# A change to a kernel

A Trainium2 kernel in Tile. Each change is traced through the code before it is run; then its result is given, and at the end why.

## The inputs

From the reference program:

~~~python
kernel_name = 'mk_macaron_d1_jaxref_r8_4bf8b1'
~~~

The reference program's inputs, by name, type and shape:

~~~text
L0_attn_x: float32 [4, 512, 256]
L0_attn_Wq: float32 [256, 256]
L0_attn_bq: float32 [256]
L0_attn_Wk: float32 [256, 256]
L0_attn_bk: float32 [256]
L0_attn_Wv: float32 [256, 256]
L0_attn_bv: float32 [256]
L0_attn_Wo: float32 [256, 256]
L0_attn_bo: float32 [256]
L0_ffn_Wg: float32 [8, 256, 256]
L0_ffn_Wu: float32 [8, 256, 256]
L0_ffn_Wd: float32 [8, 256, 256]
L0_ffn_Wr: float32 [256, 8]
L0_ffn_temperature: float32 [1]
~~~

## The kernel

This version passes the check below.

~~~python
import math
from contextlib import ExitStack
from types import SimpleNamespace
import concourse.bass as bass
import concourse.tile as tile
from concourse import mybir
from concourse.bass import IndirectOffsetOnAxis
from concourse._compat import with_exitstack
F32 = mybir.dt.float32
F16 = mybir.dt.float16
BF16 = mybir.dt.bfloat16
I32 = mybir.dt.int32
AF = mybir.ActivationFunctionType
ALU = mybir.AluOpType
AX = mybir.AxisListType
PSUM = bass.MemoryType.PSUM
DRAM = bass.MemoryType.DRAM
P = 128
B, T, D = 4, 512, 256
NT = T // P
E = 8
H, HD = 16, 16
CAP = 256
XS = 64.0
WS = 64.0
HS = 64.0
QS = 16.0
VS = 16.0
MS = QS * QS
MSHIFT = 28.0
RW = 1024.0
CENTER = 1.0 / math.e
LOWER = 0.5 - math.log(4.0 / 3.0)
UPPER = 0.5
PRI = 100
LEAD = 6
EPS = 1e-5
TINY = 1e-8
class Kern:
    def __init__(self, ctx, tc, ins, out):
        self.tc, self.nc, self.ins, self.out = tc, tc.nc, ins, out
        pool = lambda name, bufs, **kw: ctx.enter_context(tc.tile_pool(name=name, bufs=bufs, **kw))
        self.const = pool("const", 1)
        self.dram = pool("dram", 1, space=DRAM)
        self.s1 = pool("s1", 1)
        self.s2 = pool("s2", 2)
        self.s3 = pool("s3", 3)
        self.s4 = pool("s4", 8)
        self.sX = pool("sX", 3)
        self.sP = pool("sP", 8)
        self.p_gu = pool("p_gu", 3, space=PSUM)
        self.p_s = pool("p_s", 3, space=PSUM)
        self.p_av = pool("p_av", 1, space=PSUM)
        self.p_m = pool("p_m", 1, space=PSUM)
    def mark(self, label):
        pass
    def constants(self):
        nc, c = self.nc, self.const
        ones = c.tile([P, P], F16, name="ones")
        nc.gpsimd.memset(ones, 1.0)
        self.ones = ones
        ident = c.tile([P, P], F16, name="ident")
        nc.gpsimd.affine_select(ident, ones, pattern=[[1, P]], compare_op=ALU.is_equal, fill=0.0, base=0, channel_multiplier=-1)
        self.ident = ident
        ones32 = c.tile([P, P], F32, name="ones32")
        nc.gpsimd.memset(ones32, 1.0)
        ident32 = c.tile([P, P], F32, name="ident32")
        nc.gpsimd.affine_select(ident32, ones32, pattern=[[1, P]], compare_op=ALU.is_equal, fill=0.0, base=0, channel_multiplier=-1)
        self.ident32 = ident32
        tri = c.tile([P, P], F16, name="tri")
        nc.gpsimd.affine_select(tri, ones, pattern=[[1, P]], compare_op=ALU.is_gt, fill=0.0, base=0, channel_multiplier=-1)
        self.tri = tri
        causal = c.tile([P, T], BF16, name="causal")
        nc.gpsimd.memset(causal, 0.0)
        nc.gpsimd.affine_select(causal[:, T - P:T], causal[:, T - P:T], pattern=[[-1, P]], compare_op=ALU.is_ge, fill=-1e30, base=0, channel_multiplier=1)
        self.causal = causal
        maskt = c.tile([P, P], BF16, name="maskt")
        nc.gpsimd.memset(maskt, 0.0)
        nc.gpsimd.affine_select(maskt, maskt, pattern=[[1, P]], compare_op=ALU.is_ge, fill=-1e30, base=0, channel_multiplier=-1)
        self.maskt = maskt
        identb = c.tile([P, P], BF16, name="identb")
        nc.vector.tensor_copy(identb, ident)
        self.identb = identb
        iota = c.tile([P, P, E], F16, name="iota")
        nc.gpsimd.iota(iota, pattern=[[1, P], [0, E]], base=0, channel_multiplier=0, allow_small_or_imprecise_dtypes=True)
        self.iota = iota
        tok = c.tile([P, NT], F32, name="tok")
        nc.gpsimd.iota(tok, pattern=[[P, NT]], base=0, channel_multiplier=1, allow_small_or_imprecise_dtypes=True)
        self.tok = tok
        code = c.tile([P, E], F32, name="code")
        nc.gpsimd.iota(code, pattern=[[-1, E]], base=E, channel_multiplier=0, allow_small_or_imprecise_dtypes=True)
        self.code = code
        zero = c.tile([P, D], F32, name="zero")
        nc.gpsimd.memset(zero, 0.0)
        self.zero = zero
        zrow = c.tile([P, T], F16, name="zrow")
        nc.gpsimd.memset(zrow, 0.0)
        cmax = c.tile([P, E], F32, name="cmax")
        nc.gpsimd.memset(cmax, 0.0)
        self.cmax = cmax
        self.qst, self.kst = [], []
        krow = c.tile([2, 4, T], F16, name="krow")
        nc.gpsimd.memset(krow, MS)
        self.qlo = []
        for i in range(3):
            lo = self.dram.tile([8, 2 * HD, T], F16, name=f"qlo{i}")
            nc.sync.dma_start(lo[:, HD:2 * HD], zrow)
            self.qlo.append(lo)
            q = c.tile([P, 4, T], F16, name=f"qst{i}")
            k = c.tile([P, 4, T], F16, name=f"kst{i}")
            nc.gpsimd.memset(q, 0.0)
            nc.gpsimd.memset(k, 0.0)
            for j in range(2):
                nc.sync.dma_start(k[64 * j + 48:64 * j + 50], krow)
            self.qst.append(q)
            self.kst.append(k)
        self.vx = []
        for i in range(2):
            v = c.tile([P, NT * H * 17 + 15], F32, name=f"vx{i}")
            nc.gpsimd.memset(v, 1.0)
            self.vx.append(v)
    def split(self, w32, wt, scale):
        nc = self.nc
        nc.scalar.activation(wt[:, :, 0], w32, AF.Copy, scale=scale)
        nc.vector.scalar_tensor_tensor(wt[:, :, 1], w32, scale, wt[:, :, 0], op0=ALU.mult, op1=ALU.subtract)
    def load_split(self, src, name, n=D):
        w32 = self.s2.tile([P, 2, n], F32, name="f32_" + str(n))
        self.nc.sync.dma_start(w32, src.rearrange("(c p) f -> p c f", p=P))
        wt = self.const.tile([P, 2, 2, n], F16, name=name)
        self.split(w32, wt, WS)
        return wt
    def small_weights(self):
        nc, c = self.nc, self.const
        self.wr = self.load_split(self.ins["Wr"], "wr", E)
        tmp = c.tile([P, 1], F32, name="tmpr")
        nc.sync.dma_start(tmp, self.ins["temperature"].partition_broadcast(P))
        invt = c.tile([P, 1], F32, name="invt")
        nc.vector.reciprocal(invt, tmp)
        ht = c.tile([P, 1], F32, name="ht")
        nc.vector.tensor_scalar(ht, invt, 0.5 / (XS * WS), None, ALU.mult)
        self.ht = ht
    def attn_weights(self):
        nc, c = self.nc, self.const
        self.wq = self.load_split(self.ins["WqT"], "wq")
        self.wk = self.load_split(self.ins["WkT"], "wk")
        self.wv = self.load_split(self.ins["WvT"], "wv")
        self.wo = self.load_split(self.ins["WoT"], "wo")
        for n in ("bq", "bk"):
            b_ = c.tile([P, 2], F32, name=n + "0")
            nc.sync.dma_start(b_, self.ins[n].rearrange("(c p) -> p c", p=P))
            bs = c.tile([P, 2], F32, name=n + "s")
            nc.vector.tensor_scalar(bs, b_, QS, None, ALU.mult)
            setattr(self, n, bs)
        bv = c.tile([P, D], F32, name="bv")
        nc.sync.dma_start(bv, self.ins["bv"].partition_broadcast(P))
        nc.vector.tensor_scalar(bv, bv, VS, None, ALU.mult)
        self.bv = bv
        bo = c.tile([P, D], F32, name="bo")
        nc.sync.dma_start(bo, self.ins["bo"].partition_broadcast(P))
        self.bo = bo
    def ffn_weights(self, e):
        if e == 0:
            self.wg, self.wu, self.wd = [], [], []
        self.wg.append(self.load_split(self.ins["Wg"][e], f"wg{e}"))
        self.wu.append(self.load_split(self.ins["Wu"][e], f"wu{e}"))
        self.wd.append(self.load_split(self.ins["Wd"][e], f"wd{e}"))
    def layer_norm(self, x, pk):
        nc, s = self.nc, self.s2
        st = s.tile([P, NT, 6], F32, name="st")
        mv = s.tile([P, NT, 2], F32, name="mv")
        for t in range(NT):
            nc.vector.bn_stats(st[:, t, :], x[:, t, :])
        for t in range(NT):
            nc.vector.bn_aggr(mv[:, t, :], st[:, t, :])
        v = s.tile([P, NT], F32, name="ve")
        nc.vector.tensor_scalar(v, mv[:, :, 1], EPS, None, ALU.add)
        i0 = s.tile([P, NT], I32, name="i0")
        nc.vector.tensor_scalar(i0, v.bitcast(I32), 1, None, ALU.arith_shift_right)
        y = s.tile([P, NT], F32, name="y0")
        nc.vector.tensor_scalar(y.bitcast(I32), i0, -1.0, float(0x5F3759DF), ALU.mult, ALU.add)
        for i in range(3):
            a = s.tile([P, NT], F32, name="nwa")
            nc.vector.tensor_tensor(a, y, y, ALU.mult)
            b = s.tile([P, NT], F32, name="nwb")
            nc.vector.scalar_tensor_tensor(b, a, -0.5, v, op0=ALU.mult, op1=ALU.mult)
            y2 = s.tile([P, NT], F32, name="nwy")
            nc.vector.scalar_tensor_tensor(y2, b, 1.5, y, op0=ALU.add, op1=ALU.mult)
            y = y2
        rs = s.tile([P, NT], F32, name="rs")
        nc.vector.tensor_scalar(rs, y, XS, None, ALU.mult)
        nb = s.tile([P, NT], F32, name="nb")
        nc.vector.scalar_tensor_tensor(nb, mv[:, :, 0], -1.0, rs, op0=ALU.mult, op1=ALU.mult)
        xs = x
        for t in range(NT):
            nc.scalar.activation(xs[:, t, :], x[:, t, :], AF.Identity, scale=rs[:, t:t + 1], bias=nb[:, t:t + 1])
        nc.scalar.copy(pk[:, :, 0:D], xs)
        nc.vector.tensor_tensor(pk[:, :, D:2 * D], xs, pk[:, :, 0:D], ALU.subtract)
    def transposed(self, pk, name):
        xt = self.s1.tile([P, NT, 4, P], F16, name=name)
        self.nc.sync.dma_start_transpose(xt.rearrange("p t c s -> p (t c) s"), pk.rearrange("p t f -> p (t f)"))
        return xt
    def routing(self, xt, nj):
        nc, s = self.nc, self.s1
        G = [P, NT, E]
        def tl(name, shape=G, dt=F32):
            return s.tile(list(shape), dt, name=name)
        def bc(a):
            return a.unsqueeze(2).to_broadcast(G)
        lg = self.p_m.tile(G, F32, name="tp")
        for t in range(NT):
            n = 0
            for (pa, pb) in ((0, 0), (0, 1), (1, 0)):
                for c in range(2):
                    nc.tensor.matmul(lg[:, t, :], xt[:, t, 2 * pa + c, :], self.wr[:, c, pb, :], start=n == 0, stop=n == 5)
                    n += 1
        th = tl("rth")
        nc.scalar.activation(th, lg, AF.Tanh, scale=self.ht)
        inh = tl("inh")
        nc.vector.tensor_scalar(inh, th, 0.5, 0.5, ALU.mult, ALU.add)
        d0 = tl("d0")
        nc.vector.tensor_scalar(d0, inh, CENTER, None, ALU.subtract)
        dist = tl("dist")
        nc.vector.scalar_tensor_tensor(dist, d0, -1.0, d0, op0=ALU.mult, op1=ALU.max)
        ew = tl("ew")
        nc.scalar.activation(ew, dist, AF.Exp, scale=-1.0 / 0.1)
        fb = tl("fb")
        nc.scalar.activation(fb, dist, AF.Exp, scale=-1.0 / 0.3)
        z = tl("z")
        nc.vector.tensor_scalar(z, inh, LOWER, None, ALU.is_ge)
        zz = tl("zz")
        nc.vector.scalar_tensor_tensor(zz, inh, UPPER, z, op0=ALU.is_le, op1=ALU.mult)
        w = tl("w")
        nc.vector.tensor_tensor(w, ew, zz, ALU.mult)
        R = [P, NT]
        wsum = tl("wsum", R)
        nc.vector.tensor_reduce(wsum, w, AX.X, ALU.add)
        none = tl("none", R)
        nc.vector.tensor_scalar(none, wsum, TINY, None, ALU.is_lt)
        code = self.code.unsqueeze(1).to_broadcast(G)
        sel = []
        cur = fb
        for i in range(2):
            m = tl(f"m{i}", R)
            nc.vector.tensor_reduce(m, cur, AX.X, ALU.max)
            eq = tl(f"eq{i}")
            nc.vector.tensor_tensor(eq, cur, bc(m), ALU.is_equal)
            key = tl(f"key{i}")
            nc.vector.tensor_tensor(key, eq, code, ALU.mult)
            km = tl(f"km{i}", R)
            nc.vector.tensor_reduce(km, key, AX.X, ALU.max)
            se = tl(f"sel{i}")
            nc.vector.tensor_tensor(se, key, bc(km), ALU.is_equal)
            sel.append(se)
            if i == 0:
                cur = tl("fb2")
                nc.vector.scalar_tensor_tensor(cur, se, -2.0, fb, op0=ALU.mult, op1=ALU.add)
        mask = tl("mask")
        nc.vector.tensor_tensor(mask, sel[0], sel[1], ALU.add)
        fw = tl("fw")
        nc.vector.tensor_tensor(fw, fb, mask, ALU.mult)
        fs = tl("fs", R)
        nc.vector.tensor_reduce(fs, fw, AX.X, ALU.add)
        fs2 = tl("fs2", R)
        nc.vector.tensor_scalar(fs2, fs, TINY, None, ALU.max)
        fr = tl("fr", R)
        nc.vector.reciprocal(fr, fs2)
        fn = tl("fn", R)
        nc.vector.tensor_tensor(fn, fr, none, ALU.mult)
        fw2 = tl("fw2")
        nc.vector.tensor_tensor(fw2, fw, bc(fn), ALU.mult)
        wz = tl("wz")
        nc.vector.tensor_tensor(wz, w, bc(none), ALU.mult)
        wk = tl("wk_")
        nc.vector.tensor_tensor(wk, w, wz, ALU.subtract)
        wc = tl("wc")
        nc.vector.tensor_tensor(wc, wk, fw2, ALU.add)
        ws = tl("ws", R)
        nc.vector.tensor_reduce(ws, wc, AX.X, ALU.add)
        ws2 = tl("ws2", R)
        nc.vector.tensor_scalar(ws2, ws, TINY, 1.0 / RW, ALU.max, ALU.mult)
        wr = tl("wr_", R)
        nc.vector.reciprocal(wr, ws2)
        wn = tl("wn")
        nc.vector.tensor_tensor(wn, wc, bc(wr), ALU.mult)
        act = tl("act", G, F16)
        nc.vector.tensor_scalar(act, wn, 0.0, None, ALU.is_gt)
        vals = tl("vals", [P, NT, E, 3], F16)
        nc.vector.tensor_copy(vals[:, :, :, 0], bc(self.tok))
        nc.vector.tensor_copy(vals[:, :, :, 1], wn)
        nc.vector.tensor_tensor(vals[:, :, :, 2], wn, vals[:, :, :, 1], ALU.subtract)
        cnt = self.p_m.tile([P, NT + 1, E], F32, name="tp")
        nc.tensor.matmul(cnt[:, 0:NT, :], self.tri, act, start=True, stop=False)
        for k in range(1, NT):
            nc.tensor.matmul(cnt[:, k:NT, :], self.ones, act[:, 0:NT - k, :], start=False, stop=k == NT - 1)
        for t in range(NT):
            nc.tensor.matmul(cnt[:, NT, :], self.ones, act[:, t, :], start=t == 0, stop=t == NT - 1)
        tot = tl("tot", [P, E])
        nc.vector.tensor_copy(tot, cnt[:, NT, :])
        if nj == 2:
            nc.vector.tensor_tensor(self.cmax, self.cmax, tot, ALU.max)
        a = tl("pa")
        nc.vector.tensor_tensor(a, bc(self.tok), cnt[:, 0:NT, :], ALU.subtract)
        a2 = tl("pa2")
        nc.vector.tensor_tensor(a2, a, tot.unsqueeze(1).to_broadcast(G), ALU.add)
        b2 = tl("pb2")
        nc.vector.scalar_tensor_tensor(b2, a2, -1.0, cnt[:, 0:NT, :], op0=ALU.mult, op1=ALU.add)
        b3 = tl("pb3")
        nc.vector.tensor_tensor(b3, b2, act, ALU.mult)
        pos = tl("pos")
        nc.vector.tensor_tensor(pos, b3, a2, ALU.add)
        ge = [None]
        pm = pos
        for k in range(1, nj + 1 if nj < 4 else nj):
            g = tl(f"ge{k}")
            nc.vector.tensor_scalar(g, pos, float(k * P), None, ALU.is_ge)
            ge.append(g)
            if k < nj:
                q = tl(f"pm{k}")
                nc.vector.scalar_tensor_tensor(q, g, -float(P), pm, op0=ALU.mult, op1=ALU.add)
                pm = q
        rhs = tl("rhs", [P, NT, E, nj, 3], F16)
        for j in range(nj):
            mj = tl(f"mj{j}", G, F16)
            if j == 0:
                nc.vector.tensor_scalar(mj, pos, float(P), None, ALU.is_lt)
            elif j == 3:
                nc.vector.tensor_copy(mj, ge[3])
            else:
                nc.vector.tensor_tensor(mj, ge[j], ge[j + 1], ALU.subtract)
            nc.vector.tensor_tensor(rhs[:, :, :, j, :], vals, mj.unsqueeze(3).to_broadcast([P, NT, E, 3]), ALU.mult)
        pmh = tl("pmh", G, F16)
        nc.vector.tensor_copy(pmh, pm)
        lst = self.p_m.tile([P, E, nj, 3], F32, name="tp")
        for t in range(NT):
            oh = self.s2.tile([P, P, E], F16, name="oh")
            nc.vector.tensor_tensor(oh, self.iota, pmh[:, t].unsqueeze(1).to_broadcast([P, P, E]), ALU.is_equal)
            for e in range(E):
                nc.tensor.matmul(lst[:, e], oh[:, :, e], rhs[:, t, e], start=t == 0 and e == 0, stop=t == NT - 1, skip_group_check=True)
        ls = tl("ls", [P, E, nj, 3])
        nc.vector.tensor_copy(ls, lst)
        idx = self.s4.tile([P, E, nj], I32, name="idx")
        nc.vector.tensor_copy(idx, ls[:, :, :, 0])
        wv = tl("wv_", [P, E, nj])
        nc.vector.tensor_tensor(wv, ls[:, :, :, 1], ls[:, :, :, 2], ALU.add)
        wsl = self.s4.tile([P, E, nj], F32, name="wsl")
        nc.vector.tensor_scalar(wsl, wv, 0.5 / (RW * HS * WS), None, ALU.mult)
        return idx, wsl
    def gather(self, x):
        nc = self.nc
        x.xg = self.s3.tile([P, 2, 2 * D], F16, name="xg")
        for j in range(2):
            nc.gpsimd.indirect_dma_start(
                out=x.xg[:, j, :], out_offset=None, in_=x.rows[:, :],
                in_offset=IndirectOffsetOnAxis(ap=x.idx[:, x.e, x.j0 + j:x.j0 + j + 1], axis=0),
                bounds_check=T - 1, oob_is_err=True)
    def front(self, x):
        x.xe = self.s3.tile([P, 2, 4, P], F16, name="xe")
        self.nc.sync.dma_start_transpose(x.xe.rearrange("p j c s -> p (j c) s"), x.xg.rearrange("p j f -> p (j f)"))
    def mid(self, x):
        nc = self.nc
        e, xe = x.e, x.xe
        gu = []
        for wt in (self.wg[e], self.wu[e]):
            ps = self.p_gu.tile([P, 2, 2 * P], F32, name="gu")
            gu.append(ps)
            for f in range(2):
                n = 0
                for c in range(2):
                    for (pw, px) in ((0, 0), (0, 1), (1, 0)):
                        nc.tensor.matmul(ps[:, f, :], wt[:, c, pw, f * P:(f + 1) * P], xe[:, :, 2 * px + c, :], start=n == 0, stop=n == 5)
                        n += 1
        with self.tc.high_priority(PRI):
            th = self.s2.tile([P, 2, 2 * P], F32, name="th")
            nc.scalar.activation(th, gu[0], AF.Tanh, scale=0.5 / (XS * WS))
            nc.vector.scalar_tensor_tensor(th, th, 1.0, gu[0], op0=ALU.add, op1=ALU.mult)
            h32 = th
            nc.vector.scalar_tensor_tensor(h32, th, HS / (2.0 * XS * XS * WS * WS), gu[1], op0=ALU.mult, op1=ALU.mult)
            x.hh = self.s2.tile([P, 2, 2, 2 * P], F16, name="hh")
            nc.scalar.copy(x.hh[:, 0], h32)
            nc.vector.tensor_tensor(x.hh[:, 1], h32, x.hh[:, 0], ALU.subtract)
    def back(self, x):
        nc = self.nc
        e, hh = x.e, x.hh
        y = self.p_gu.tile([P, 2, D], F32, name="gu")
        for j in range(2):
            n = 0
            for f in range(2):
                for (ph, pw) in ((0, 0), (0, 1), (1, 0)):
                    nc.tensor.matmul(y[:, j, :], hh[:, ph, f, j * P:(j + 1) * P], self.wd[e][:, f, pw, :], start=n == 0, stop=n == 5)
                    n += 1
        with self.tc.high_priority(PRI):
            ys = self.s2.tile([P, 2, D], F32, name="ys")
            for j in range(2):
                nc.scalar.activation(ys[:, j, :], y[:, j, :], AF.Copy, scale=x.wsl[:, e, x.j0 + j:x.j0 + j + 1])
            for j in range(2):
                nc.gpsimd.indirect_dma_start(
                    out=x.acc[j][:, :], out_offset=IndirectOffsetOnAxis(ap=x.idx[:, e, x.j0 + j:x.j0 + j + 1], axis=0),
                    in_=ys[:, j, :], in_offset=None, bounds_check=T - 1, oob_is_err=True, compute_op=ALU.add)
    def rows3(self, a):
        return a.rearrange("(t p) d -> p t d", p=P)
    def ffn_prep(self, x, src, rows, acc, nj):
        nc = self.nc
        nc.sync.dma_start(self.rows3(acc[0]), src)
        nc.sync.dma_start(self.rows3(acc[1]), self.zero.unsqueeze(1).to_broadcast([P, NT, D]))
        pk = self.s2.tile([P, NT, 2 * D], F16, name="pk")
        self.layer_norm(x, pk)
        xt = self.transposed(pk, "xt")
        nc.sync.dma_start(self.rows3(rows), pk)
        return self.routing(xt, nj)
    def sum_acc(self, acc):
        nc = self.nc
        xa = self.sX.tile([P, NT, D], F32, name="x4")
        nc.sync.dma_start(xa, self.rows3(acc[0]))
        nc.gpsimd.dma_start(xa, self.rows3(acc[1]), accum_op=ALU.add)
        return xa
    def attn_steps(self, b, acc, then):
        nc = self.nc
        st = {}
        def start():
            self.mark(f"A{b}.start")
            x1 = self.sum_acc(acc)
            pk = self.s2.tile([P, NT, 2 * D], F16, name="pk")
            self.layer_norm(x1, pk)
            st["xt"] = self.transposed(pk, "xta")
        def values(u):
            self.mark(f"A{b}.v{u}")
            xt, vx = st["xt"], self.vx[b % 2]
            ps = self.p_s.tile([P, 2, D], F32, name="ps")
            for k in range(2):
                t = 2 * u + k
                n = 0
                for (pa, pb) in ((0, 0), (0, 1), (1, 0)):
                    for c in range(2):
                        nc.tensor.matmul(ps[:, k, :], xt[:, t, 2 * pa + c, :], self.wv[:, c, pb, :], start=n == 0, stop=n == 5)
                        n += 1
            heads = lambda a: a.rearrange("p k (h d) -> p k h d", d=HD)
            vs = vx[:, 2 * u * H * 17:2 * (u + 1) * H * 17].rearrange("p (t h d) -> p t h d", t=2, d=17)[:, :, :, 0:HD]
            nc.vector.scalar_tensor_tensor(vs, heads(ps), VS / (XS * WS), heads(self.bv.unsqueeze(1).to_broadcast([P, 2, D])), op0=ALU.mult, op1=ALU.add)
        def qk(hf):
            self.mark(f"A{b}.qk{hf}")
            xt = st["xt"]
            i = (2 * b + hf) % 3
            for wt, bias, nm in ((self.wq, self.bq, "q"), (self.wk, self.bk, "k")):
                ps = self.p_s.tile([P, T], F32, name="ps")
                n = 0
                for c in range(2):
                    for (pw, px) in ((0, 0), (0, 1), (1, 0)):
                        nc.tensor.matmul(ps, wt[:, c, pw, hf * P:(hf + 1) * P], xt[:, :, 2 * px + c, :], start=n == 0, stop=n == 5)
                        n += 1
                q32 = self.s2.tile([P, T], F32, name="f32_256")
                nc.scalar.activation(q32, ps, AF.Identity, scale=QS / (XS * WS), bias=bias[:, hf:hf + 1])
                qhl = self.s2.tile([P, 2, T], F16, name="qhl")
                nc.scalar.copy(qhl[:, 0, :], q32)
                nc.vector.tensor_tensor(qhl[:, 1, :], q32, qhl[:, 0, :], ALU.subtract)
                heads = lambda a: a.rearrange("(g j d) n -> j d g n", j=2, d=HD)
                if nm == "q":
                    stk = self.qst[i]
                    hi = self.dram.tile([P, T], F16, name=f"qh{b}{hf}")
                    nc.sync.dma_start(hi, qhl[:, 0, :])
                    lo = self.qlo[i]
                    nc.sync.dma_start(lo[:, 0:HD], qhl[:, 1, :])
                    for j in range(2):
                        for r in range(2):
                            nc.sync.dma_start(stk[64 * j + 16 * r:64 * j + 16 * r + 16], heads(hi)[j])
                        nc.sync.dma_start(stk[64 * j + 32:64 * j + 64], lo.rearrange("(g j) d n -> j d g n", j=2)[j])
                else:
                    stk = self.kst[i]
                    kd = self.dram.tile([2, P, T], F16, name=f"kd{b}{hf}")
                    nc.sync.dma_start(kd.rearrange("r p n -> p r n"), qhl)
                    for j in range(2):
                        for r, hl in enumerate((0, 1, 0)):
                            nc.sync.dma_start(stk[64 * j + 16 * r:64 * j + 16 * r + 16], heads(kd[hl])[j])
        def maxes(hf, g):
            self.mark(f"A{b}.max{hf}{g}")
            if g == 0:
                st["mx", hf] = self.s2.tile([P, NT, 2, 4], F32, name="mx")
            mx = st["mx", hf]
            i = (2 * b + hf) % 3
            q, k = self.qst[i], self.kst[i]
            def one(ps, off, g, j, t):
                n = (t + 1) * P
                r = slice(64 * j, 64 * j + 64)
                nc.tensor.matmul(ps[:, off:off + n], q[r, g, t * P:(t + 1) * P], k[r, g, 0:n], start=True, stop=True)
            def red(ps, off, g, j, t):
                n = (t + 1) * P
                junk = self.s2.tile([P, T], BF16, name="junk")
                nc.vector.tensor_tensor_reduce(junk[:, 0:n], ps[:, off:off + n], self.causal[:, T - n:T], 1.0, 0.0, ALU.add, ALU.max, mx[:, t, j, g:g + 1])
            grps = []
            for j in range(2):
                grps += [((0, g, j, 3),), ((0, g, j, 2), (384, g, j, 0))]
                if g % 2:
                    grps.append(((0, g - 1, j, 1), (256, g, j, 1)))
            for grp in grps:
                ps = self.p_s.tile([P, T], F32, name="ps")
                for a in grp:
                    one(ps, *a)
                for a in grp:
                    red(ps, *a)
        def mrows(hf):
            self.mark(f"A{b}.mr{hf}")
            mx = st["mx", hf]
            mn = self.s2.tile([P, NT, 2, 4], F32, name="mn")
            nc.vector.tensor_scalar(mn, mx, -1.0 / MS, MSHIFT, ALU.mult, ALU.add)
            mhl = self.s2.tile([P, NT, 2, 2, 4], F16, name="mhl")
            nc.vector.tensor_copy(mhl[:, :, :, 0, :], mn)
            nc.vector.tensor_tensor(mhl[:, :, :, 1, :], mn, mhl[:, :, :, 0, :], ALU.subtract)
            tm = self.p_s.tile([16, T], F16, name="ps")
            for t in range(NT):
                nc.tensor.transpose(tm[:, t * P:(t + 1) * P], mhl[:, t], self.ident)
            mt = self.s2.tile([16, T], F16, name="mt")
            nc.vector.tensor_copy(mt, tm)
            for j in range(2):
                for hl in range(2):
                    r = 8 * j + 4 * hl
                    d = 64 * j + 48 + hl
                    nc.sync.dma_start(self.qst[(2 * b + hf) % 3][d:d + 1], mt[r:r + 4, :])
        def attend(hf, gg, part):
            self.mark(f"A{b}.at{hf}{gg}{part}")
            q, k, vx = self.qst[(2 * b + hf) % 3], self.kst[(2 * b + hf) % 3], self.vx[b % 2]
            if part == 0 and hf == 0 and gg == 0:
                st["cx"] = self.s1.tile([P, NT, H, HD], F32, name="cx")
            if part == 0:
                st["av"] = self.p_av.tile([P, T], F32, name="av")
            av = st["av"]
            def scores(ps, off, i, kt):
                g, j = 2 * gg + i // 2, i % 2
                r = slice(64 * j, 64 * j + 64)
                nc.tensor.matmul(ps[:, off:off + T - kt * P], k[r, g, kt * P:(kt + 1) * P], q[r, g, kt * P:T], start=True, stop=False)
                nc.tensor.matmul(ps[:, off:off + P], self.identb, self.maskt, start=False, stop=True)
            def probs(ps):
                pe = self.sP.tile([P, T], F32, name="pe")
                nc.scalar.activation(pe, ps, AF.Exp, scale=0.25 / MS)
                return pe
            def accum(kt, ops):
                hd = 8 * hf + 4 * gg
                for i in range(4):
                    pe, off = ops[i]
                    v0 = 17 * (kt * H + hd + i)
                    nc.tensor.matmul(
                        av[32 * i:32 * i + 32, kt * P:T], vx[:, v0:v0 + 32], pe[:, off:off + T - kt * P],
                        start=kt == 0, stop=kt == 2, tile_position=(0, 32 * i))
            if part == 0:
                ops = []
                for i in range(4):
                    ps = self.p_s.tile([P, T], F32, name="ps")
                    scores(ps, 0, i, 0)
                    ops.append((probs(ps), 0))
                accum(0, ops)
            elif part == 1:
                ops = []
                for i in range(4):
                    ps = self.p_s.tile([P, T], F32, name="ps")
                    scores(ps, 0, i, 3)
                    scores(ps, P, i, 1)
                    ops.append(probs(ps))
                accum(1, [(o, P) for o in ops])
                accum(3, [(o, 0) for o in ops])
            else:
                ops = [None] * 4
                for i in range(2):
                    ps = self.p_s.tile([P, T], F32, name="ps")
                    scores(ps, 0, i, 2)
                    scores(ps, 256, i + 2, 2)
                    o = probs(ps)
                    ops[i], ops[i + 2] = (o, 0), (o, 256)
                accum(2, ops)
                ct = self.s1.tile([P, T], F32, name="ct")
                nc.scalar.copy(ct, av)
                pc = self.p_s.tile([P, NT, 4, 32], F32, name="ps")
                for t in range(NT):
                    nc.tensor.transpose(pc[:, t], ct[:, t * P:(t + 1) * P], self.ident32)
                rc = self.s2.tile([P, NT, 4], F32, name="rc")
                nc.vector.reciprocal(rc, pc[:, :, :, 16])
                hd = 8 * hf + 4 * gg
                nc.vector.tensor_tensor(st["cx"][:, :, hd:hd + 4, :], pc[:, :, :, 0:HD], rc.unsqueeze(3).to_broadcast([P, NT, 4, HD]), ALU.mult)
        def finish():
            self.mark(f"A{b}.fin")
            cx = st["cx"].rearrange("p t h d -> p t (h d)")
            pk = self.s2.tile([P, NT, 2 * D], F16, name="pk")
            nc.scalar.copy(pk[:, :, 0:D], cx)
            nc.vector.tensor_tensor(pk[:, :, D:2 * D], cx, pk[:, :, 0:D], ALU.subtract)
            st["ct"] = self.transposed(pk, "xt")
        def project():
            self.mark(f"A{b}.wo")
            ct = st["ct"]
            x1 = self.sum_acc(acc)
            nc.gpsimd.tensor_tensor(x1, x1, self.bo.unsqueeze(1).to_broadcast([P, NT, D]), ALU.add)
            x2 = self.sX.tile([P, NT, D], F32, name="x4")
            for u in range(2):
                ps = self.p_s.tile([P, 2, D], F32, name="ps")
                for k in range(2):
                    t = 2 * u + k
                    n = 0
                    for (pa, pb) in ((0, 0), (0, 1), (1, 0)):
                        for c in range(2):
                            nc.tensor.matmul(ps[:, k, :], ct[:, t, 2 * pa + c, :], self.wo[:, c, pb, :], start=n == 0, stop=n == 5)
                            n += 1
                nc.vector.scalar_tensor_tensor(x2[:, 2 * u:2 * u + 2, :], ps, 1.0 / (VS * WS), x1[:, 2 * u:2 * u + 2, :], op0=ALU.mult, op1=ALU.add)
            then(x2)
        return SimpleNamespace(start=start, qk=qk, values=values, maxes=maxes, mrows=mrows, attend=attend, finish=finish, project=project)
    def load_x(self, b):
        x = self.sX.tile([P, NT, D], F32, name="x4")
        self.nc.sync.dma_start(x, self.rows3(self.ins["x"][b]))
        return x
    def store(self, b, acc):
        r = self.sum_acc(acc)
        self.nc.sync.dma_start(self.rows3(self.out[b]), r)
    def scratch(self, tag):
        rows = self.dram.tile([T, 2 * D], F16, name="rows" + tag)
        acc = [self.dram.tile([T, D], F32, name=f"acc{tag}{j}") for j in range(2)]
        return rows, acc
@with_exitstack
def macaron_kernel(ctx: ExitStack, tc: tile.TileContext, ins, out, nb=B):
    K = Kern(ctx, tc, ins, out)
    nc = tc.nc
    K.constants()
    K.small_weights()
    F1 = [K.scratch(f"a{b}") for b in range(nb)]
    F2 = [K.scratch(f"b{b}") for b in range(nb)]
    lists = {}
    def prep1(b):
        K.mark(f"P1.{b}")
        lists[1, b] = K.ffn_prep(K.load_x(b), ins["x"][b].rearrange("(t p) d -> p t d", p=P), *F1[b], 2)
    def prep2(b, x2):
        K.mark(f"P2.{b}")
        lists[2, b] = K.ffn_prep(x2, x2, *F2[b], 2)
    units = [(1, b) for b in range(nb)] + [(2, b) for b in range(nb)]
    stream = [(u, b, e) for u, b in units for e in range(E)]
    made = {}
    def item(i):
        if i not in made:
            u, b, e = stream[i]
            x = made[i] = SimpleNamespace(e=e, j0=0)
            x.rows, x.acc = (F1 if u == 1 else F2)[b]
            x.idx, x.wsl = lists[u, b]
            K.gather(x)
        return made[i]
    def expert(i):
        u, b, e = stream[i]
        K.mark(f"X{u}{b}.{e}")
        if i == 0:
            K.front(item(0))
            K.ffn_weights(0)
        for d in (1, 2):
            if i + d < len(stream) and stream[i + d][:2] in lists:
                item(i + d)
        if u == 1 and b == 0 and e + 1 < E:
            K.ffn_weights(e + 1)
        if i + 1 < len(stream) and i + 1 in made:
            K.front(made[i + 1])
            made[i + 1].ready = True
        x = item(i)
        if i and not hasattr(x, "ready"):
            K.front(x)
        K.mid(x)
        K.back(x)
    A = [K.attn_steps(b, F1[b][1], lambda x2, b=b: prep2(b, x2)) for b in range(nb)]
    plan = [(-1.5, K.attn_weights)]
    for h in range(2 * nb):
        a, hf = A[h // 2], h % 2
        if hf == 0:
            plan.append((h + 0.05, a.start))
        plan.append((h + 0.6 - 0.4 * hf, lambda a=a, hf=hf: a.qk(hf)))
        for g in range(4):
            plan.append((h + 1.05 + 0.15 * g, lambda a=a, hf=hf, g=g: a.maxes(hf, g)))
        plan.append((h + 1.7, lambda a=a, hf=hf: a.mrows(hf)))
        if hf == 0:
            for u in range(2):
                plan.append((h + 2.0 + 0.02 * u, lambda a=a, u=u: a.values(u)))
        for gg in range(2):
            for part in range(3):
                plan.append((h + 2.1 + 0.45 * gg + 0.15 * part, lambda a=a, hf=hf, gg=gg, part=part: a.attend(hf, gg, part)))
        if hf == 1:
            plan.append((h + 2.99, a.finish))
            plan.append((h + 3.4, a.project))
    plan.sort(key=lambda s: s[0])
    main = [(1.0, lambda i=i: expert(i)) for i in range(len(stream))]
    for k in range(1, nb):
        main.insert(3 * k - 1, (0.0, lambda k=k: prep1(k)))
    prep1(0)
    if nb == 1:
        steps = main[:E] + plan + main[E:]
    else:
        lo, hi = E + nb - 1, len(main) - E - LEAD
        t0, t1 = plan[0][0], plan[-1][0]
        keyed = [(i, s) for i, s in enumerate(m[1] for m in main)]
        keyed += [(lo - 0.5 + (t - t0) / (t1 - t0) * (hi - lo), s) for t, s in plan]
        steps = sorted(keyed, key=lambda s: s[0])
    for _, s in steps:
        s()
    for b in range(nb):
        K.store(b, F2[b][1])
    general(K, nb)
def general(K, nb):
    nc = K.nc
    most = K.const.tile([P, 1], F32, name="most")
    nc.vector.tensor_reduce(most, K.cmax, AX.X, ALU.max)
    mosti = K.const.tile([P, 1], I32, name="mosti")
    nc.vector.tensor_copy(mosti, most)
    n = nc.values_load(mosti[0:1, 0:1], min_val=0, max_val=T)
    with K.tc.If(n > CAP):
        for b in range(nb):
            F1, F2 = K.scratch(f"g{b}"), K.scratch(f"h{b}")
            def ffn(x, rows, acc):
                idx, wsl = K.ffn_prep(x, x, rows, acc, NT)
                for e in range(E):
                    for j0 in range(0, NT, 2):
                        i = SimpleNamespace(e=e, j0=j0, rows=rows, acc=acc, idx=idx, wsl=wsl)
                        K.gather(i)
                        K.front(i)
                        K.mid(i)
                        K.back(i)
            ffn(K.load_x(b), *F1)
            a = K.attn_steps(b, F1[1], lambda x2: ffn(x2, *F2))
            a.start()
            for u in range(2):
                a.values(u)
            for hf in range(2):
                a.qk(hf)
                for g in range(4):
                    a.maxes(hf, g)
                a.mrows(hf)
                for gg in range(2):
                    for part in range(3):
                        a.attend(hf, gg, part)
            a.finish()
            a.project()
            K.store(b, F2[1])
_OUTS = [((B, T, D), "float32")]
def kernel(**inputs):
    import numpy as _np
    import concourse.bacc as _bacc
    import concourse.tile as _tile
    from concourse import mybir as _mybir
    from concourse.bass_utils import run_bass_kernel_spmd as _run
    lay = {
        "x": inputs["L0_attn_x"],
        "WqT": inputs["L0_attn_Wq"].T, "WkT": inputs["L0_attn_Wk"].T,
        "WvT": inputs["L0_attn_Wv"].T, "WoT": inputs["L0_attn_Wo"].T,
        "bq": inputs["L0_attn_bq"], "bk": inputs["L0_attn_bk"],
        "bv": inputs["L0_attn_bv"], "bo": inputs["L0_attn_bo"],
        "Wg": inputs["L0_ffn_Wg"], "Wu": inputs["L0_ffn_Wu"], "Wd": inputs["L0_ffn_Wd"],
        "Wr": inputs["L0_ffn_Wr"], "temperature": inputs["L0_ffn_temperature"],
    }
    nc = _bacc.Bacc("TRN2", target_bir_lowering=False, num_devices=1)
    arrays, args = {}, {}
    for name, a in lay.items():
        a = _np.ascontiguousarray(a)
        arrays[f"in_{name}_dram"] = a
        args[name] = nc.dram_tensor(f"in_{name}_dram", a.shape, _mybir.dt.from_np(a.dtype), kind="ExternalInput").ap()
    outs = []
    for i, (shape, dtype) in enumerate(_OUTS):
        dt = _mybir.dt.from_np(_np.dtype(dtype))
        outs.append(nc.dram_tensor(f"out_{i}_dram", shape, dt, kind="ExternalOutput").ap())
    with _tile.TileContext(nc) as tc:
        macaron_kernel(tc, args, outs[0])
    r = _run(nc, [arrays], core_ids=[0])
    return r.results[0]["out_0_dram"]
~~~

## The check

Each version is built for the chip and then run in the instruction-level simulator with its race detector on. The run must end, and the outputs must be finite and agree with the reference within bounds. A version can fail by a data race, a semaphore race, a deadlock, NaN or inf, wrong values, a read of memory that it has not written, or a refusal by the build. The simulator fills memory that was never written with NaN and refuses most reads of bytes that still belong to an earlier tile. Tile gives a tile its slot at its first write; tiles of one tag take their slots in the order in which the code first writes them, while other ready work may be reordered; a deadlock over slots is found when the kernel is built.

## Change 1, to the kernel above

~~~diff
--- before.py
+++ after.py
@@ -356,37 +356,39 @@
     def front(self, x):
         x.xe = self.s3.tile([P, 2, 4, P], F16, name="xe")
         self.nc.sync.dma_start_transpose(x.xe.rearrange("p j c s -> p (j c) s"), x.xg.rearrange("p j f -> p (j f)"))
-    def mid(self, x):
+    def product(self, x, wt):
+        ps = self.p_gu.tile([P, 2, 2 * P], F32, name="gu")
+        for f in range(2):
+            n = 0
+            for c in range(2):
+                for (pw, px) in ((0, 0), (0, 1), (1, 0)):
+                    self.nc.tensor.matmul(ps[:, f, :], wt[:, c, pw, f * P:(f + 1) * P], x.xe[:, :, 2 * px + c, :], start=n == 0, stop=n == 5)
+                    n += 1
+        return ps
+    def gate(self, x):
         nc = self.nc
-        e, xe = x.e, x.xe
-        gu = []
-        for wt in (self.wg[e], self.wu[e]):
-            ps = self.p_gu.tile([P, 2, 2 * P], F32, name="gu")
-            gu.append(ps)
-            for f in range(2):
-                n = 0
-                for c in range(2):
-                    for (pw, px) in ((0, 0), (0, 1), (1, 0)):
-                        nc.tensor.matmul(ps[:, f, :], wt[:, c, pw, f * P:(f + 1) * P], xe[:, :, 2 * px + c, :], start=n == 0, stop=n == 5)
-                        n += 1
+        g = self.product(x, self.wg[x.e])
         with self.tc.high_priority(PRI):
-            th = self.s2.tile([P, 2, 2 * P], F32, name="th")
-            nc.scalar.activation(th, gu[0], AF.Tanh, scale=0.5 / (XS * WS))
-            nc.vector.scalar_tensor_tensor(th, th, 1.0, gu[0], op0=ALU.add, op1=ALU.mult)
-            h32 = th
-            nc.vector.scalar_tensor_tensor(h32, th, HS / (2.0 * XS * XS * WS * WS), gu[1], op0=ALU.mult, op1=ALU.mult)
+            x.th = self.s2.tile([P, 2, 2 * P], F32, name="th")
+            nc.scalar.activation(x.th, g, AF.Tanh, scale=0.5 / (XS * WS))
+            nc.vector.scalar_tensor_tensor(x.th, x.th, 1.0, g, op0=ALU.add, op1=ALU.mult)
+    def up(self, x):
+        nc = self.nc
+        u = self.product(x, self.wu[x.e])
+        with self.tc.high_priority(PRI):
+            nc.vector.scalar_tensor_tensor(x.th, x.th, HS / (2.0 * XS * XS * WS * WS), u, op0=ALU.mult, op1=ALU.mult)
             x.hh = self.s2.tile([P, 2, 2, 2 * P], F16, name="hh")
-            nc.scalar.copy(x.hh[:, 0], h32)
-            nc.vector.tensor_tensor(x.hh[:, 1], h32, x.hh[:, 0], ALU.subtract)
+            nc.scalar.copy(x.hh[:, 0], x.th)
+            nc.vector.tensor_tensor(x.hh[:, 1], x.th, x.hh[:, 0], ALU.subtract)
     def back(self, x):
         nc = self.nc
         e, hh = x.e, x.hh
         y = self.p_gu.tile([P, 2, D], F32, name="gu")
-        for j in range(2):
-            n = 0
-            for f in range(2):
-                for (ph, pw) in ((0, 0), (0, 1), (1, 0)):
-                    nc.tensor.matmul(y[:, j, :], hh[:, ph, f, j * P:(j + 1) * P], self.wd[e][:, f, pw, :], start=n == 0, stop=n == 5)
+        n = 0
+        for (ph, pw) in ((0, 0), (0, 1), (1, 0)):
+            for j in range(2):
+                for f in range(2):
+                    nc.tensor.matmul(y[:, j, :], hh[:, ph, f, j * P:(j + 1) * P], self.wd[e][:, f, pw, :], start=n == 0, stop=n >= 10, skip_group_check=True)
                     n += 1
         with self.tc.high_priority(PRI):
             ys = self.s2.tile([P, 2, D], F32, name="ys")
@@ -633,27 +635,36 @@
             x = made[i] = SimpleNamespace(e=e, j0=0)
             x.rows, x.acc = (F1 if u == 1 else F2)[b]
             x.idx, x.wsl = lists[u, b]
-            K.gather(x)
+            x.done = set()
         return made[i]
+    def ahead(i, d):
+        i += d
+        if i < len(stream) and (not d or stream[i][:2] in lists):
+            return item(i)
+    def stage(x, name):
+        if x is not None and name not in x.done:
+            x.done.add(name)
+            getattr(K, name)(x)
     def expert(i):
         u, b, e = stream[i]
         K.mark(f"X{u}{b}.{e}")
         if i == 0:
-            K.front(item(0))
             K.ffn_weights(0)
-        for d in (1, 2):
-            if i + d < len(stream) and stream[i + d][:2] in lists:
-                item(i + d)
+        for d in (1, 2, 3):
+            stage(ahead(i, d), "gather")
         if u == 1 and b == 0 and e + 1 < E:
             K.ffn_weights(e + 1)
-        if i + 1 < len(stream) and i + 1 in made:
-            K.front(made[i + 1])
-            made[i + 1].ready = True
+        for d in (0, 1, 2):
+            x = ahead(i, d)
+            stage(x, "gather")
+            stage(x, "front")
         x = item(i)
-        if i and not hasattr(x, "ready"):
-            K.front(x)
-        K.mid(x)
-        K.back(x)
+        stage(x, "gate")
+        if i:
+            stage(item(i - 1), "back")
+        stage(x, "up")
+        if i + 1 == len(stream) or stream[i + 1][:2] not in lists:
+            stage(x, "back")
     A = [K.attn_steps(b, F1[b][1], lambda x2, b=b: prep2(b, x2)) for b in range(nb)]
     plan = [(-1.5, K.attn_weights)]
     for h in range(2 * nb):
@@ -708,7 +719,8 @@
                         i = SimpleNamespace(e=e, j0=j0, rows=rows, acc=acc, idx=idx, wsl=wsl)
                         K.gather(i)
                         K.front(i)
-                        K.mid(i)
+                        K.gate(i)
+                        K.up(i)
                         K.back(i)
             ffn(K.load_x(b), *F1)
             a = K.attn_steps(b, F1[1], lambda x2: ffn(x2, *F2))
~~~

### Trace

1. The diff, hunk by hunk.
 - `mid` becomes `product`, `gate` and `up`. Tags: "gu" in `p_gu` (3 slots, one bank each), "th" and "hh" in `s2` (2 slots each). `x.th` now lives from `gate` to `up`.
 - `back`: the loops become pass, j, f. One `start` at n == 0, `stop=n >= 10`, `skip_group_check=True`, on a single "gu" bank.
 - `item` no longer calls `K.gather(x)`; it sets `x.done`. New helpers `ahead` and `stage` are added.
 - `expert`: gathers for d = 1, 2, 3; fronts for d = 0, 1, 2; then `gate`, the previous item's `back`, `up`, and at a boundary its own `back`. Tags "xg" and "xe" in `s3` (3 slots each).
 - `general`: `K.mid(i)` becomes `K.gate(i)` and `K.up(i)`.

2. `product`, `gate`, `up`. Twelve matmuls go into one [P, 2, 256] fp32 tile, 2 KiB, with the same start and stop flags as before. The gate's g is read by the Tanh and by the in-place `scalar_tensor_tensor`; u is read once in `up`. VectorE takes one PSUM input in each. `x.th` is written in `gate` before `up` reads it, under the same attribute. Legal, and the values match the old chain.

3. `back` accumulation. Does the second half survive a single start? Order: n = 0, 1 are j=0 f=0, 1; n = 2, 3 are j=1 f=0, 1; then 4, 5 j=0, 6, 7 j=1, 8, 9 j=0, 10, 11 j=1. The matmul at n=0 clears the written bits of the whole bank, so n=2 finds clear bits in columns 256 to 511 and overwrites; n=3 onwards adds. The Trainium skill's PSUM page gives exactly this idiom for groups in disjoint columns of one bank. `stop` never falls on j=0, but that page says `last_mm` has no observable effect, and the printed flag skips the group check. Six products per half are still summed: closed.

4. Late `back` against the reader of acc. Could `a.start` for batch b be emitted before its last expert's scatter? `main` has 64 + 3 = 67 entries, with the preps at indices 2, 5 and 8, so expert i ≥ 6 sits at i + 3. lo = 11, hi = 67 − 8 − 6 = 53, t0 = −1.5, t1 = 10.4, so key = 10.5 + (t + 1.5) × 3.529.
 - b=0: start at t = 0.05 gives 15.97; back(7) is emitted in expert 8, index 11.
 - b=1: 23.03; back(15) in expert 16, index 19.
 - b=2: 30.09; back(23) in expert 24, index 27.
 - b=3: 37.15; back(31) in expert 32, index 35, since project(0) at 31.32 has filled `lists[2, 0]`.
 
 Expert 63 runs its own back before `K.store`. The scatter always precedes the read in the code.

5. "gu", "th" and "hh" slots in steady state. Order is g0, u0, g1, y0, u1, g2, y1, u2. g1 takes the third slot; y0 needs g0 released, which happens in gate(0); u1 needs u0 released, in up(0). hh2 needs hh0 released by back(0), emitted in expert 1. th2 needs th0, last read in up(0). Nothing waits on later work.

6. "xg" and "xe" on the first trip, i = 0. `prep1(0)` has run, so `lists` holds (1, 0). The only remaining line under `if i == 0:` is `K.ffn_weights(0)`; the removed `K.front(item(0))` was what gathered item 0 first. Then `for d in (1, 2, 3): stage(ahead(i, d), "gather")` creates items 1, 2 and 3 and gathers each: xg1, xg2, xg3 are first written, in that order. `self.s3 = pool("s3", 3)`, so all three "xg" slots are taken.

7. Still i = 0, the loop `for d in (0, 1, 2)`. With d=0, `stage(x, "gather")` finds "gather" absent from item 0's `done` and calls `K.gather`. xg0 is the fourth tile of the tag and needs a slot given up by xg1, xg2 or xg3. Their only readers are the transposes in `front(1)`, `front(2)` and `front(3)`.

8. Can `front(1)` run ahead and free xg1? It writes a new "xe" tile. The code's order of first writes for "xe" is xe0 (d=0), xe1 (d=1), xe2 (d=2). Three "xe" slots are free, so space is no obstacle, but tiles of one tag are first written in code order, so xe1 cannot be written before xe0. xe0 is the transpose of xg0. Hence xg0 waits for the release of xg1, the release waits for the write of xe1, that waits in order behind xe0, and xe0 waits for xg0. xg2 and xg3 free later still, by xe2 and by expert 1's front(3).

9. Does another line break the ring? No other consumer of xg1 exists and no other call gathers item 0 earlier. `prep1` touches neither tag. The other direction is also closed: xg order 1, 2, 3, 0 is fixed by the same rule, so xg0 cannot take a slot first. The cycle involves no timing.

10. Later trips, for completeness. At expert 1 only item 4's gather would be new, and it needs one slot released by the front of an earlier item already emitted; at i = 30 the gather of 33 needs xg30, transposed at expert 28. The steady state is sound, so the fault lies in the first trip alone.

11. `general` calls gather, front, gate, up and back in order for each item; no slot is held across items there. No fault added.

12. Weighing. The restructured accumulation and the deferred scatters hold up by steps 3 to 5. The first trip gathers items 1, 2, 3 before 0 into three slots, and the "xe" order forbids the release that item 0 needs. This is certain on every schedule and is met while slots are assigned during the build, before any value exists. The forecast is a deadlock over the "xg" slots.

Verdict before the run: it deadlocks (chance of passing: 4 in 100).

### Result

The version deadlocked.

~~~text
DeadlockException: Deadlock detected!
Tile xg_481 (needed by I-484, InstDMACopy from kernel.py::352) is waiting for a slot of tag 'xg' (without tag= or offset=, a tile's tag is its name) of pool 's3' (bufs=3); all of that tag's slots are held by xg_445, xg_452, xg_459.
Tile vals_6157 (needed by I-6158, InstTensorCopy from kernel.py::288) is waiting for a slot of tag 'vals' (without tag= or offset=, a tile's tag is its name) of pool 's1' (bufs=1); all of that tag's slots are held by vals_4649.
If the tiles on a line above must be live at the same time, raise bufs= for their tag or give some of them another tag.
  line 767, in kernel: with _tile.TileContext(nc) as tc:
~~~

## Trying a fix

Steps 6 to 8 found this fault: xg_445, xg_452 and xg_459 are items 1, 2 and 3, and xg_481, needed by I-484, is item 0. The vals_6157 line, behind vals_4649, is likely a consequence in a later routing. Item 0 must be gathered and transposed before the loop over (1, 2, 3).

~~~diff
--- before.py
+++ after.py
@@ -650,4 +650,6 @@
         K.mark(f"X{u}{b}.{e}")
         if i == 0:
+            stage(item(0), "gather")
+            stage(item(0), "front")
             K.ffn_weights(0)
         for d in (1, 2, 3):
~~~

The "xg" order becomes 0, 1, 2, 3, and xg3 takes the slot that the already emitted front(0) releases; "xe" starts with xe0. The `done` set keeps later loops from repeating either stage. Afterwards the gather of i + 3 needs front(i), and the front of i + 2 needs up(i - 1), both earlier in the code. No tile is added. The remaining risk is a second fault behind the vals line or in the deferred `back`, though steps 3 to 5 hold. Chance of passing: 88 in 100.

The patched version passed the check.

The pass confirms that the first-trip cycle is gone and that no fault behind it stops the check; the patched version was not run on a chip. The patch cures the fault, with the deepened prefetch and deferred `back` kept. "Item 0 must be gathered and transposed before the loop" is too strong: its gather need only precede item 3's in the code. The early `front` was not tested alone.

## Why change 1 failed

The deciding rule, stated with the check, is that tiles of one tag are first written in code order. A tile whose slot depends on the release of later items therefore waits forever when the reader that releases them stands, in its own tag, behind that tile's reader. Before the change, `K.front(item(0))` gathered and transposed item 0 ahead of the prefetch loop.

On a chip. The build stops while the instructions are being ordered, so no program exists and nothing reaches a chip.

The trace in hindsight. Steps 6 to 8 decided it, and step 9 rightly found no other line that breaks the ring. The recounts of step 4 hold: 67 entries, lo = 11, hi = 53, keys 15.97, 23.03, 30.09 and 37.15.

The patched version leaves the single-start accumulation of step 3, the deferred scatters of step 4 and the slot order of step 5 as they were, so its pass supports those closures in the simulator. It also agrees with step 10, that the fault lay in the first trip alone.

To carry over. When a prefetch loop in Tile is reordered or deepened, list the first writes of each tag on the first trip: if the item consumed first is gathered after as many later items as there are slots, and its consumer's tag is ordered the other way, the build deadlocks.
